# A change to a kernel

A Trainium2 kernel in raw Bass. Each change is traced through the code before it is run; then its result is given, and at the end why.

## The inputs

From the reference program:

~~~python
kernel_name = 'mk_dlrm_tower_d1_rec_r8_8f3510'
~~~

The reference program's inputs, by name, type and shape:

~~~text
dense_ctx: float32 [1024, 16]
ids: int32 [1024, 32]
tbl_0: float32 [1000, 32]
tbl_1: float32 [125000, 32]
tbl_2: float32 [125000, 32]
tbl_3: float32 [12500, 32]
tbl_4: float32 [12500, 32]
tbl_5: float32 [1000, 32]
tbl_6: float32 [1000, 32]
tbl_7: float32 [1250, 32]
tbl_8: float32 [12500, 32]
tbl_9: float32 [12500, 32]
tbl_10: float32 [12500, 32]
tbl_11: float32 [1000, 32]
tbl_12: float32 [12500, 32]
tbl_13: float32 [1000, 32]
tbl_14: float32 [1000, 32]
tbl_15: float32 [12500, 32]
tbl_16: float32 [125000, 32]
tbl_17: float32 [1250, 32]
tbl_18: float32 [125000, 32]
tbl_19: float32 [1250, 32]
tbl_20: float32 [1250, 32]
tbl_21: float32 [12500, 32]
tbl_22: float32 [1000, 32]
tbl_23: float32 [12500, 32]
tbl_24: float32 [1000, 32]
tbl_25: float32 [1250, 32]
tbl_26: float32 [125000, 32]
tbl_27: float32 [1000, 32]
tbl_28: float32 [125000, 32]
tbl_29: float32 [1250, 32]
tbl_30: float32 [1250, 32]
tbl_31: float32 [1250, 32]
W_top1: float32 [272, 512]
b_top1: float32 [512]
W_top2: float32 [512, 256]
b_top2: float32 [256]
W_top3: float32 [256, 1]
L0_rec_filter_0: float32 [1, 1024, 128]
L0_rec_filter_1: float32 [1, 4096, 128]
~~~

## The kernel

This version passes the check below. Lines that stand in the diff are not repeated here, as marked.

~~~python
from contextlib import ExitStack
import numpy as np
import concourse.bass as bass
from concourse import mybir
ALU = mybir.AluOpType
ACT = mybir.ActivationFunctionType
AX = mybir.AxisListType
F32 = mybir.dt.float32
F32R = mybir.dt.float32r
I32 = mybir.dt.int32
P = 128
B, F, D, N = 1024, 32, 32, 128
GROUPS = B // P
CPG = 8
DPC = D // CPG
COLS = DPC * P
CHUNKS = GROUPS * CPG
# ... lines 18 to 32 stand in the diff
    if s < HEAD:
        return s + PER - HEAD
    k, j = divmod(s - HEAD, PER)
    return j + 2 if k == LAST else j
def decode(s):
    j = place(s)
# ... lines 39 to 89 stand in the diff
        zsum = sb("zsum", [P, 2, B])
        wt1_sb = sb("wt1_sb", [P, 2, H1])
        wt1d_sb = sb("wt1d_sb", [DENSE, H1])
        wt2_sb = sb("wt2_sb", [P, H1 // P, H2])
        wt3_sb = sb("wt3_sb", [P, H2 // P])
        bt1_sb = sb("bt1_sb", [P, H1 // P])
# ... lines 96 to 110 stand in the diff
        y_sb = ring[0:1, 6 * 512:8 * 512]
        ids_in, f1_in, f0_in, const_in, tower_in = (
# ... lines 113 to 141 stand in the diff
            sp.dma_start(wt3_sb[:], wt3).then_inc(tower_in, 16)
# ... lines 143 to 148 stand in the diff
        @block.gpsimd
        def _(pool):
            def load_ids(g):
                nc.gpsimd.tensor_copy(ids_now[:], ids_sb[:, g, :] if isinstance(g, int)
                                      else ids_sb[:, bass.ds(g, 1), :].rearrange("p a f -> p (a f)")
                                      ).then_inc(ids_ready, 1)
                pool.wait_ge(ids_ready, g + 1)
            def gather(f):
# ... lines 157 to 188 stand in the diff
                        gather(f)
            pool.wait_ge(ids_in, 16)
# ... lines 191 to 225 stand in the diff
            def store_e4(c):
                act.wait_ge(e4_spread, c + 1)
                nc.scalar.activation(e4[:], misc[:], ACT.Copy).then_inc(e4_ready, 1)
            def round_16(c):
                act.wait_ge(p16_ready, c + 1)
# ... lines 231 to 280 stand in the diff
            relu_c0(0, 0)
            for s in range(2, HEAD):
                round_step(s, static)
                if s == 3:
                    store_est(1, 1)
                if s == 5:
                    store_e4(1)
            with act.Fori(0, (CHUNKS - 2) // 2) as i:
                iteration(0, i)
# ... lines 290 to 302 stand in the diff
                    if half:
                        act.wait_ge(y_sum, 1)
                    nc.scalar.activation(h2[:, m], acc1[:, m], ACT.Relu,
                                         bias=bt2_sb[:, m:m + 1]).then_inc(h2_ready, 1)
                act.wait_ge(y_sum, half + 1)
                nc.scalar.activation(y_sb[:, 512 * half:512 * (half + 1)], acc0[0:1, :],
                                     ACT.Copy).then_inc(y_ready, 1)
        @block.vector
        def _(dve):
            def product(s, n):
                layer, c, item = decode(s)
# ... lines 314 to 339 stand in the diff
                    dve.wait_ge(x16_ready, c)
                nc.vector.tensor_tensor(p16[:], misc[:], e4[:], ALU.mult).then_inc(p16_ready, 1)
            def lo_16(c):
                dve.wait_ge(x16_hi, c + 1)
                nc.vector.tensor_tensor(x16[F:2 * F], p16[F:2 * F], x16[F:2 * F].bitcast(F32),
                                        ALU.subtract).then_inc(x16_ready, 1)
            def zslice(layer, g):
# ... lines 347 to 356 stand in the diff
                z = zslice(1, g)
                nc.vector.scalar_tensor_tensor(out=z, in0=acc1[:, parity], scalar=0.0, in1=z,
                                               op0=ALU.max, op1=ALU.add).then_inc(z1_added, 1)
            def iteration(k, base=None):
# ... lines 361 to 382 stand in the diff
            dve.wait_ge(split_hi, 1)
            nc.vector.tensor_tensor(f16[2 * F:3 * F], w0a_raw[2 * F:3 * F, 4, :],
                                    f16[2 * F:3 * F].bitcast(F32), ALU.subtract).then_inc(split_lo, 1)
            nc.vector.memset(f16[3 * F:4 * F].bitcast(F32), 0.0).then_inc(split_lo, 1)
            dve.wait_ge(split_hi, 2)
            nc.vector.tensor_tensor(f0l[:], w0a_raw[:, 0:4, :], f0h[:].bitcast(F32),
                                    ALU.subtract).then_inc(split_lo, 1)
            dve.wait_ge(split_hi, 3)
            nc.vector.tensor_tensor(f1l[:], w1_raw, f1h[:].bitcast(F32),
                                    ALU.subtract).then_inc(split_lo, 1)
            dve.wait_ge(consts_ready, 2)
# ... lines 394 to 410 stand in the diff
                iteration(1, i)
# ... lines 412 to 419 stand in the diff
            for half in range(2):
                for layer in range(2):
                    gs = slice(half * GROUPS // 2, (half + 1) * GROUPS // 2)
                    nc.vector.tensor_reduce(
                        zsum[:, layer, 512 * half:512 * (half + 1)].rearrange("p (g b) -> p g b", b=P),
                        zacc[:, layer, gs, :].rearrange("p g (d b) -> p g b d", b=P),
                        AX.X, ALU.add).then_inc(z_ready, 1)
        @block.tensor
# ... lines 428 to 464 stand in the diff
                pe.matmul(acc0[:], f16[:], x16[:], start=False, stop=True).then_inc(acc0_done, 1)
            def turn(c):
                pe.wait_ge(staged, c + 1)
# ... lines 468 to 474 stand in the diff
                pe.wait_ge(est_ready, c + 1)
                pe.matmul(misc[:], shift[:, 5], est[:, parity], start=True,
                          stop=True).then_inc(e4_spread, 1)
# ... lines 478 to 484 stand in the diff
                    products(s, n)
# ... lines 486 to 503 stand in the diff
            products(1, static)
            products_16(0)
            for s in range(2, 2 + AHEAD):
                spread_step(s, static)
            for s in range(2, HEAD):
                if s == 3:
                    turn(1)
                if s == 5:
                    spread_e4(1, 1)
                spread_step(s + AHEAD, static)
                products(s, static)
            with pe.Fori(0, (CHUNKS - 2) // 2) as i:
                iteration(0, i)
# ... lines 517 to 523 stand in the diff
                for m in range(H1 // P):
# ... lines 525 to 531 stand in the diff
                              stop=True).then_inc(h1_sum, 1)
                for m in range(H2 // P):
                    if half:
                        pe.wait_ge(h2_ready, m + 1)
                    for t in range(H1 // P):
                        if m == 0:
                            pe.wait_ge(h1_ready, 4 * half + t + 1)
                        mm = pe.matmul(acc1[:, m], wt2_sb[:, t, m * P:(m + 1) * P], h1[:, t],
                                       start=(t == 0), stop=(t == H1 // P - 1))
                    mm.then_inc(h2_sum, 1)
                if half:
                    pe.wait_ge(y_ready, 1)
                for t in range(H2 // P):
                    pe.wait_ge(h2_ready, 2 * half + t + 1)
                    mm = pe.matmul(acc0[0:1, :], wt3_sb[:, t:t + 1], h2[:, t],
# ... lines 547 to 562 stand in the diff
    from concourse.bass_utils import run_bass_kernel_spmd
    x = {k: np.asarray(v) for k, v in inputs.items()}
    f0 = x["L0_rec_filter_0"][0].reshape(F, F, N)
    f = np.arange(F)
    w0a = np.zeros((P, 5, N), np.float32)
    w0b = np.zeros((P, 4, N), np.float32)
    for s in range(16):
        r = slice((s % 4) * F, (s % 4 + 1) * F)
        w0a[r, s // 4] = f0[f, (f + s) % F]
        if s:
# ... lines 573 to 579 stand in the diff
        "dense_t": np.ascontiguousarray(x["dense_ctx"].T),
        "wt1": x["W_top1"][:2 * N], "wt1d": x["W_top1"][2 * N:], "wt2": x["W_top2"],
        "wt3": np.ascontiguousarray(x["W_top3"].reshape(H2 // P, P).T),
        "bt1": np.ascontiguousarray(x["b_top1"].reshape(H1 // P, P).T),
        "bt2": np.ascontiguousarray(x["b_top2"].reshape(H2 // P, P).T),
    }
    arrays = {f"in_{k}": np.ascontiguousarray(v) for k, v in arrays.items()}
    nc = bacc.Bacc("TRN2", target_bir_lowering=False, num_devices=1)
    ap = {k: nc.dram_tensor(k, v.shape, mybir.dt.from_np(v.dtype), kind="ExternalInput").ap()
          for k, v in arrays.items()}
    out = nc.dram_tensor("out", (B,), F32, kind="ExternalOutput").ap()
    build(nc, [ap[f"in_tbl_{i}"] for i in range(F)], ap["in_ids"], ap["in_w0a"], ap["in_w0b"],
          ap["in_w1"], ap["in_consts"], ap["in_dense_t"], ap["in_wt1"], ap["in_wt1d"], ap["in_wt2"],
          ap["in_wt3"], ap["in_bt1"], ap["in_bt2"], out)
    r = run_bass_kernel_spmd(nc, [arrays], core_ids=[0])
    return r.results[0]["out"].reshape(B, 1)
~~~

## The check

Each version is built for the chip and then run in the instruction-level simulator with its race detector on. The run must end, and the outputs must be finite and agree with the reference within bounds. A version can fail by a data race, a semaphore race, a deadlock, NaN or inf, wrong values, a read of memory that it has not written, or a refusal by the build. The simulator fills memory that was never written with NaN and refuses most reads of bytes that still belong to an earlier tile.

## Change 1, to the kernel above

~~~diff
--- before.py
+++ after.py
@@ -18,15 +18,18 @@
 LAST = CHUNKS - 1
 TILES0 = 4
 DENSE, H1, H2 = 16, 512, 256
-PAIRS = F // 2
-HALF = PAIRS // 2
+HPT, MPT = 4, 32
+HG, MG = F // HPT, N // MPT
+PAIRS = HG * MG // 2
+EARLY, LATE = 4, 12
 PER = 2 + PAIRS
-HEAD = 2 + HALF
+HEAD = 2 + EARLY
 STEPS = CHUNKS * PER
 AHEAD = 4
 DELTA = 2
-SPREADS, PRODS, HIS, LOS = 2, 4, 6, 4
-DVE_SUBS = (1, 4, 6, 9, 12, 14, 17)
+BANKS, PRODS, HIS, LOS = 4, 6, 4, 4
+POOL, DVE, FULL = range(3)
+KIND = [{"P": POOL, "D": DVE, "F": FULL}[x] for x in "PDPFPFPDFPPFPDFPFP"]
 def place(s):
     if s < 2:
         return s
@@ -39,51 +42,73 @@
     k = -1 if s < HEAD else (s - HEAD) // PER
     if j < 2:
         return 0, k + 1, j
-    if j < 2 + HALF:
-        return 1, k, j - 2 + HALF
-    return 1, k + 1, j - 2 - HALF
-def on_dve(s):
-    return place(s) in DVE_SUBS
-DVE_PER = len(DVE_SUBS)
-POOL_PER = PER - DVE_PER
-DVE_BEFORE = [0]
+    if j < 2 + LATE:
+        return 1, k, j - 2 + EARLY
+    return 1, k + 1, j - 2 - LATE
+def kind(s):
+    return KIND[place(s)]
+BEFORE = [[0, 0, 0]]
 for _s in range(STEPS):
-    DVE_BEFORE.append(DVE_BEFORE[-1] + on_dve(_s))
-def dve_before(s):
-    return DVE_BEFORE[s]
-def pool_before(s):
-    return s - DVE_BEFORE[s]
+    BEFORE.append([c + (kind(_s) == x) for x, c in enumerate(BEFORE[-1])])
+RATE = [KIND.count(x) for x in range(3)]
+SPLIT_RATE = RATE[POOL] + RATE[DVE]
+def before(s, x):
+    return BEFORE[s][x]
+def split_before(s):
+    return BEFORE[s][POOL] + BEFORE[s][DVE]
+def split_step(i):
+    s = i
+    while split_before(s + 1) <= i:
+        s += 1
+    return s
+BANK, FREED = [], []
+_last, _n = {}, 0
+for _s in range(STEPS):
+    _layer, _, _item = decode(_s)
+    _w = 2 if _layer == 0 else 1
+    if _layer == 1 and _item % 2:
+        BANK.append(BANK[-1])
+        FREED.append(None)
+    else:
+        BANK.append(_n % BANKS)
+        FREED.append(max((_last.get((_n + x) % BANKS, -1) for x in range(_w))))
+        _n += _w
+    for _x in range(_w):
+        _last[BANK[-1] + _x] = _s
 def last_step(chunk):
-    return HEAD + PER * chunk + (1 if chunk < LAST else -1) + HALF
+    return HEAD + PER * chunk + (1 if chunk < LAST else -1) + LATE
+FULL_ITEMS = [(j - 2 + EARLY if j < 2 + LATE else j - 2 - LATE) for j in range(2, PER) if KIND[j] == FULL]
 def build(nc, tables, ids, w0a, w0b, w1, consts, dense_t, wt1, wt1d, wt2, wt3, bt1, bt2, out):
     with ExitStack() as ctx:
         def sb(name, shape, dt=F32):
             return ctx.enter_context(nc.sbuf_tensor(name, shape, dt))
         def sem(name):
             return ctx.enter_context(nc.semaphore(name))
-        spread = ctx.enter_context(nc.psum_tensor("spread", [P, SPREADS, 2, COLS], F32))
+        espread = ctx.enter_context(nc.psum_tensor("espread", [P, BANKS, COLS], F32))
         acc1 = ctx.enter_context(nc.psum_tensor("acc1", [P, 2, COLS], F32))
         acc0 = ctx.enter_context(nc.psum_tensor("acc0", [P, COLS], F32))
         misc = ctx.enter_context(nc.psum_tensor("misc", [P, COLS], F32))
         prod = sb("prod", [P, PRODS, 2, COLS])
         hi = sb("hi", [P, HIS, 2, COLS], F32R)
         lo = sb("lo", [P, LOS, 2, COLS], F32R)
-        f1h = sb("f1h", [P, F, N], F32R)
-        f1l = sb("f1l", [P, F, N], F32R)
+        f1h = sb("f1h", [P, HG * MG, N], F32R)
+        f1l = sb("f1l", [P, HG * MG, N], F32R)
+        f1 = sb("f1", [P, len(FULL_ITEMS), 2, N])
         f0h = sb("f0h", [P, TILES0, N], F32R)
         f0l = sb("f0l", [P, TILES0, N], F32R)
         f16 = sb("f16", [P, N], F32R)
-        pick = sb("pick", [P, F, P], F32R)
+        pick = sb("pick", [P, HG, P], F32R)
         shift = sb("shift", [P, 6, P], F32R)
         ident = sb("ident", [P, P])
         ids_sb = sb("ids_sb", [P, GROUPS, F], I32)
         ids_now = sb("ids_now", [P, F], I32)
         rows = sb("rows", [P, F, D])
-        emb = sb("emb", [P, 2 * CPG, DPC, 2 * F], F32R)
-        stage = sb("stage", [P, DPC, 2, 2 * F])
+        emb = sb("emb", [P, 2, F, D])
+        stage = sb("stage", [P, DPC, 4, F], F32R)
         est = sb("est", [P, 2, COLS], F32R)
         e4 = sb("e4", [P, COLS])
-        c0 = sb("c0", [P, 2, COLS])
+        c0 = sb("c0", [P, COLS])
+        cspread = sb("cspread", [P, 2, MG, COLS])
         p16 = sb("p16", [P, COLS])
         x16 = sb("x16", [P, COLS], F32R)
         zacc = sb("zacc", [P, 2, GROUPS, COLS])
@@ -96,15 +121,15 @@
         bt2_sb = sb("bt2_sb", [P, H2 // P])
         dense_sb = sb("dense_sb", [DENSE, B])
         raw = zacc[:].rearrange("p a g c -> p (a g c)")
-        w1_raw = raw[:, 0:F * N].rearrange("p (h n) -> p h n", n=N)
+        w1_raw = raw[:, 0:HG * MG * N].rearrange("p (t n) -> p t n", n=N)
         at = F * N
         w0a_raw = raw[:, at:at + 5 * N].rearrange("p (t n) -> p t n", n=N)
         at += 5 * N
         w0b_raw = raw[:, at:at + 4 * N].rearrange("p (t n) -> p t n", n=N)
         at += 4 * N
-        pick_raw = raw[:, at:at + F]
-        at += F
-        shift_raw = raw[:, at:at + 6 * P].rearrange("p (t n) -> p t n", n=P)
+        const_raw = raw[:, at:at + (HG + 6) * P]
+        pick_raw = const_raw[:, 0:HG * P].rearrange("p (t n) -> p t n", n=P)
+        shift_raw = const_raw[:, HG * P:].rearrange("p (t n) -> p t n", n=P)
         ring = prod[:].rearrange("p a b c -> p (a b c)")
         h1 = ring[:, 0:4 * 512].rearrange("p (m c) -> p m c", c=512)
         h2 = ring[:, 4 * 512:6 * 512].rearrange("p (m c) -> p m c", c=512)
@@ -113,29 +138,38 @@
             sem(x) for x in ("ids_in", "f1_in", "f0_in", "const_in", "tower_in"))
         split_hi, f0_sum, split_lo, consts_ready, cleared = (
             sem(x) for x in ("split_hi", "f0_sum", "split_lo", "consts_ready", "cleared"))
-        ids_ready, gathered, emb_hi, emb_ready = (
-            sem(x) for x in ("ids_ready", "gathered", "emb_hi", "emb_ready"))
-        staged, turned, est_ready, e4_spread, e4_ready = (
-            sem(x) for x in ("staged", "turned", "est_ready", "e4_spread", "e4_ready"))
+        ids_ready, gathered, emb_ready = (sem(x) for x in ("ids_ready", "gathered", "emb_ready"))
+        stage_zero, stage_hi, staged, turned, est_ready, e4_spread, e4_ready = (
+            sem(x) for x in ("stage_zero", "stage_hi", "staged", "turned", "est_ready", "e4_spread", "e4_ready"))
         spread_ready, prod_ready, hi_ready, lo_pool, lo_dve, step_done = (
             sem(x) for x in ("spread_ready", "prod_ready", "hi_ready", "lo_pool", "lo_dve", "step_done"))
         s16_spread, p16_ready, x16_hi, x16_ready, acc0_done, c0_ready = (
             sem(x) for x in ("s16_spread", "p16_ready", "x16_hi", "x16_ready", "acc0_done", "c0_ready"))
+        cspread_in = [sem("cspread_in_even"), sem("cspread_in_odd")]
         z0_added, z1_added, z_ready = (sem(x) for x in ("z0_added", "z1_added", "z_ready"))
         h1_sum, h1_ready, h2_sum, h2_ready, y_sum, y_ready, stored = (
             sem(x) for x in ("h1_sum", "h1_ready", "h2_sum", "h2_ready", "y_sum", "y_ready", "stored"))
+        CSPREAD = 16 * MG * HPT
+        TOWER_IN = 16 * (len(FULL_ITEMS) + 7)
         def two(ap):
             return ap.unsqueeze(1).to_broadcast([P, 2, COLS])
+        def emb_chunk(c):
+            g = c // CPG
+            if isinstance(c, int):
+                return emb[:, g % 2, :, c % CPG * DPC:(c % CPG + 1) * DPC].rearrange("p f d -> p d f")
+            return emb[:, bass.ds(g % 2, 1), :, bass.ds((c % CPG) * DPC, DPC)].rearrange(
+                "p a f d -> p d (a f)")
         block = ctx.enter_context(nc.Block())
         @block.sync
         def _(sp):
             sp.dma_start(ids_sb[:], ids.rearrange("(g p) f -> p g f", p=P)).then_inc(ids_in, 16)
-            sp.dma_start(raw[:, F * N + 9 * N:F * N + 9 * N + F + 6 * P],
-                         consts[:, 0:F + 6 * P]).then_inc(const_in, 16)
-            sp.dma_start(ident[:], consts[:, F + 6 * P:]).then_inc(const_in, 16)
+            sp.dma_start(const_raw, consts[:, 0:(HG + 6) * P]).then_inc(const_in, 16)
+            sp.dma_start(ident[:], consts[:, (HG + 6) * P:]).then_inc(const_in, 16)
             sp.dma_start(w0a_raw, w0a).then_inc(f0_in, 16)
             sp.dma_start(w0b_raw, w0b).then_inc(f0_in, 16)
             sp.dma_start(w1_raw, w1).then_inc(f1_in, 16)
+            for i, item in enumerate(FULL_ITEMS):
+                sp.dma_start(f1[:, i], w1[:, 2 * item:2 * item + 2]).then_inc(tower_in, 16)
             sp.dma_start(wt1_sb[:], wt1.rearrange("(t p) n -> p t n", p=P)).then_inc(tower_in, 16)
             sp.dma_start(wt1d_sb[:], wt1d).then_inc(tower_in, 16)
             sp.dma_start(wt2_sb[:], wt2.rearrange("(t p) n -> p t n", p=P)).then_inc(tower_in, 16)
@@ -143,6 +177,21 @@
             sp.dma_start(bt1_sb[:], bt1).then_inc(tower_in, 16)
             sp.dma_start(bt2_sb[:], bt2).then_inc(tower_in, 16)
             sp.dma_start(dense_sb[:], dense_t).then_inc(tower_in, 16)
+            def spread_c0(ready, parity, used):
+                sp.wait_ge(c0_ready, ready)
+                if used is not None:
+                    sp.wait_ge(prod_ready, used)
+                for mg in range(MG):
+                    for r in range(HPT):
+                        sp.dma_start(cspread[MPT * r:MPT * (r + 1), parity, mg, :],
+                                     c0[MPT * mg:MPT * (mg + 1), :]).then_inc(cspread_in[parity], 16)
+            spread_c0(1, 0, None)
+            spread_c0(2, 1, None)
+            with sp.Fori(0, (CHUNKS - 2) // 2) as i:
+                counts = [(sp.snap(i * 2 + c + 1), sp.snap(i * (2 * PER) + last_step(c - 2) + 1))
+                          for c in (2, 3)]
+                for parity, (ready, used) in enumerate(counts):
+                    spread_c0(ready, parity, used)
             sp.wait_ge(y_ready, 2)
             sp.dma_start(out.unsqueeze(0), y_sb).then_inc(stored, 16)
             sp.wait_ge(stored, 16)
@@ -157,32 +206,25 @@
                 nc.gpsimd.indirect_dma_start(
                     rows[:, f, :], None, tables[f],
                     bass.IndirectOffsetOnAxis(ap=ids_now[:, f:f + 1], axis=0)).then_inc(gathered, 16)
-            def split_rows(g, parity, first=False):
+            def keep_rows(g, parity):
                 pool.wait_ge(gathered, (g + 1) * (16 * F))
-                if not first:
+                if not (isinstance(g, int) and g < 2):
                     pool.wait_ge(staged, (g - 1) * CPG)
-                src = rows[:].rearrange("p f d -> p d f")
-                if isinstance(parity, int):
-                    half = emb[:, CPG * parity:CPG * (parity + 1), :, :]
-                else:
-                    half = emb[:, bass.ds(parity * CPG, CPG), :, :]
-                half = half.rearrange("p c d x -> p (c d) x")
-                nc.gpsimd.tensor_copy(half[:, :, 0:F], src).then_inc(emb_hi, 1)
-                pool.wait_ge(emb_hi, g + 1)
-                nc.gpsimd.tensor_tensor(half[:, :, F:2 * F], src, half[:, :, 0:F].bitcast(F32),
-                                        ALU.subtract).then_inc(emb_ready, 1)
-                pool.wait_ge(emb_ready, g + 1)
+                half = emb[:, parity] if isinstance(parity, int) else \
+                    emb[:, bass.ds(parity, 1)].rearrange("p a f d -> p (a f) d")
+                nc.gpsimd.dma_start(half, rows[:]).then_inc(emb_ready, 16)
             def sub(s, base=None, per=0):
                 def n(rate, const):
                     return const if base is None else base * (rate * per) + const
-                pool.wait_ge(hi_ready, n(PER, s + 1))
-                if s >= LOS:
-                    pool.wait_ge(step_done, n(PER, s + 1 - LOS))
-                nc.gpsimd.tensor_tensor(lo[:, s % LOS], prod[:, s % PRODS],
-                                        hi[:, s % HIS].bitcast(F32), ALU.subtract).then_inc(lo_pool, 1)
+                i = split_before(s)
+                pool.wait_ge(hi_ready, n(SPLIT_RATE, i + 1))
+                if i >= LOS:
+                    pool.wait_ge(step_done, n(PER, split_step(i - LOS) + 1))
+                nc.gpsimd.tensor_tensor(lo[:, i % LOS], prod[:, s % PRODS],
+                                        hi[:, i % HIS].bitcast(F32), ALU.subtract).then_inc(lo_pool, 1)
             def iteration(k, fields, base=None, per=0):
-                js = range(HALF if k == LAST else PER)
-                mine = [s for s in (HEAD + k * PER + j for j in js) if not on_dve(s)]
+                js = range(LATE if k == LAST else PER)
+                mine = [s for s in (HEAD + k * PER + j for j in js) if kind(s) == POOL]
                 for i, s in enumerate(mine):
                     sub(s, base, per)
                     for f in fields[len(fields) * i // len(mine):len(fields) * (i + 1) // len(mine)]:
@@ -191,35 +233,33 @@
             load_ids(0)
             for f in range(F):
                 gather(f)
-            split_rows(0, 0, first=True)
+            keep_rows(0, 0)
+            pool.wait_ge(emb_ready, 16)
             load_ids(1)
             for s in range(HEAD):
-                if not on_dve(s):
+                if kind(s) == POOL:
                     sub(s)
-            for k in range(6):
-                iteration(k, range(6 * k, min(6 * k + 6, F)))
-            split_rows(1, 1, first=True)
+            for k in range(5):
+                iteration(k, range(F * k // 5, F * (k + 1) // 5))
+            keep_rows(1, 1)
+            iteration(5, range(0))
             with pool.Fori(0, GROUPS - 2) as i:
+                pool.wait_ge(emb_ready, i * 16 + 32)
                 load_ids(i + 2)
                 for m in range(CPG):
-                    fields = range(5 * m, min(5 * m + 5, F))
-                    iteration(6 + m, fields, i, CPG)
-                split_rows(i + 2, i % 2)
+                    iteration(6 + m, range(F * m // 7, F * (m + 1) // 7) if m < 7 else range(0), i, CPG)
+                    if m == 6:
+                        keep_rows(i + 2, i % 2)
             for k in range(6 + CPG * (GROUPS - 2), CHUNKS):
                 iteration(k, range(0))
         @block.scalar
         def _(act):
-            def stage_chunk(c, ring_at, group):
-                act.wait_ge(emb_ready, group + 1)
-                if not (isinstance(c, int) and c == 0):
+            def stage_chunk(c):
+                static = isinstance(c, int)
+                act.wait_ge(emb_ready, (c // CPG + 1) * 16)
+                if not (static and c == 0):
                     act.wait_ge(turned, c)
-                src = emb[:].bitcast(F32).rearrange("p a d x -> p (a d x)")
-                size = DPC * 2 * F
-                src = (src[:, bass.ds(ring_at * size, size)] if not isinstance(ring_at, int)
-                       else src[:, ring_at * size:(ring_at + 1) * size])
-                src = src.rearrange("p (d x) -> p d x", d=DPC)
-                nc.scalar.activation(stage[:], src.unsqueeze(2).to_broadcast([P, DPC, 2, 2 * F]),
-                                     ACT.Copy).then_inc(staged, 1)
+                nc.scalar.activation(stage[:, :, 0, :], emb_chunk(c), ACT.Copy).then_inc(stage_hi, 1)
             def store_est(c, parity):
                 act.wait_ge(turned, c + 1)
                 nc.scalar.activation(est[:, parity], misc[:], ACT.Copy).then_inc(est_ready, 1)
@@ -231,50 +271,52 @@
                 if not (isinstance(c, int) and c == 0):
                     act.wait_ge(acc0_done, c)
                 nc.scalar.activation(x16[:], p16[:], ACT.Copy).then_inc(x16_hi, 1)
-            def relu_c0(c, parity, used=None):
+            def relu_c0(c, parity):
                 act.wait_ge(acc0_done, c + 1)
-                if used is not None:
-                    act.wait_ge(prod_ready, used)
-                nc.scalar.activation(c0[:, parity], acc0[:], ACT.Relu).then_inc(c0_ready, 1)
+                if not (isinstance(c, int) and c == 0):
+                    act.wait_ge(z0_added, c + 1)
+                    act.wait_ge(cspread_in[1 - parity], ((c - 1) // 2 + 1) * (16 * MG * HPT))
+                nc.scalar.activation(c0[:], acc0[:], ACT.Relu).then_inc(c0_ready, 1)
             def round_step(s, n):
+                if kind(s) == FULL:
+                    return
+                i = split_before(s)
                 act.wait_ge(prod_ready, n(PER, s + 1))
-                if s >= HIS:
-                    act.wait_ge(step_done, n(PER, s + 1 - HIS))
-                nc.scalar.activation(hi[:, s % HIS], prod[:, s % PRODS], ACT.Copy).then_inc(hi_ready, 1)
+                if i >= HIS:
+                    act.wait_ge(step_done, n(PER, split_step(i - HIS) + 1))
+                nc.scalar.activation(hi[:, i % HIS], prod[:, s % PRODS], ACT.Copy).then_inc(hi_ready, 1)
             def iteration(k, base=None):
                 def n(rate, const):
                     return const if base is None else base * (rate * 2) + const
-                for j in range(HALF if k == LAST else PER):
+                for j in range(LATE if k == LAST else PER):
                     s = HEAD + k * PER + j
                     round_step(s, n)
                     j = place(s)
                     if j == 2 and k < LAST:
                         round_16(n(1, k + 1))
-                    if j == 5 and k + 2 < CHUNKS:
-                        c = n(1, k + 2)
-                        stage_chunk(c, c % (2 * CPG), c // CPG)
+                    if j == 7 and k + 2 < CHUNKS:
+                        stage_chunk(n(1, k + 2))
                     if j == 6 and k < LAST:
-                        relu_c0(n(1, k + 1), (k + 1) % 2, n(PER, last_step(k - 1) + 1))
-                    if j == 9 and k + 2 < CHUNKS:
+                        relu_c0(n(1, k + 1), (k + 1) % 2)
+                    if j == 12 and k + 2 < CHUNKS:
                         store_est(n(1, k + 2), k % 2)
-                    if j == 12 and k + 2 < CHUNKS:
+                    if j == 15 and k + 2 < CHUNKS:
                         store_e4(n(1, k + 2))
             def static(rate, const):
                 return const
             act.wait_ge(const_in, 32)
             nc.scalar.activation(shift[:], shift_raw, ACT.Copy).then_inc(consts_ready, 1)
-            nc.scalar.activation(pick[:], pick_raw.unsqueeze(2).to_broadcast([P, F, P]),
-                                 ACT.Copy).then_inc(consts_ready, 1)
+            nc.scalar.activation(pick[:], pick_raw, ACT.Copy).then_inc(consts_ready, 1)
             act.wait_ge(f0_in, 32)
             nc.scalar.activation(f16[:], w0a_raw[:, 4, :], ACT.Copy).then_inc(split_hi, 1)
             act.wait_ge(f0_sum, 1)
             nc.scalar.activation(f0h[:], w0a_raw[:, 0:4, :], ACT.Copy).then_inc(split_hi, 1)
             act.wait_ge(f1_in, 16)
             nc.scalar.activation(f1h[:], w1_raw, ACT.Copy).then_inc(split_hi, 1)
-            stage_chunk(0, 0, 0)
+            stage_chunk(0)
             store_est(0, 0)
             store_e4(0)
-            stage_chunk(1, 1, 0)
+            stage_chunk(1)
             round_step(0, static)
             round_step(1, static)
             round_16(0)
@@ -290,13 +332,13 @@
                 iteration(1, i)
             iteration(LAST - 1)
             iteration(LAST)
-            act.wait_ge(tower_in, 16 * 7)
+            act.wait_ge(tower_in, TOWER_IN)
             for half in range(2):
                 for m in range(H1 // P):
                     act.wait_ge(h1_sum, 4 * half + m + 1)
                     if half:
                         act.wait_ge(h2_sum, 2)
-                    nc.scalar.activation(h1[:, m], spread[:, m // 2, m % 2], ACT.Relu,
+                    nc.scalar.activation(h1[:, m], espread[:, m], ACT.Relu,
                                          bias=bt1_sb[:, m:m + 1]).then_inc(h1_ready, 1)
                 for m in range(H2 // P):
                     act.wait_ge(h2_sum, 2 * half + m + 1)
@@ -314,26 +356,33 @@
                 dve.wait_ge(spread_ready, n(PER, s + 1))
                 if s >= PRODS:
                     old = s - PRODS
-                    if on_dve(old):
-                        dve.wait_ge(lo_dve, n(DVE_PER, dve_before(old) + 1))
-                    else:
-                        dve.wait_ge(lo_pool, n(POOL_PER, pool_before(old) + 1))
+                    used, rate = {POOL: (lo_pool, RATE[POOL]), DVE: (lo_dve, RATE[DVE]),
+                                  FULL: (step_done, PER)}[kind(old)]
+                    count = old if kind(old) == FULL else before(old, kind(old))
+                    dve.wait_ge(used, n(rate, count + 1))
                 if layer == 0:
                     if item == 0:
                         dve.wait_ge(e4_ready, n(1, c + 1))
-                    other = e4[:]
+                    a, b = espread[:, BANK[s]:BANK[s] + 2], two(e4[:])
                 else:
                     if item == 0:
-                        dve.wait_ge(c0_ready, n(1, c + 1))
-                    other = c0[:, c % 2]
-                nc.vector.tensor_tensor(prod[:, s % PRODS], spread[:, s % SPREADS], two(other),
-                                        ALU.mult).then_inc(prod_ready, 1)
+                        dve.wait_ge(cspread_in[c % 2], n(CSPREAD // 2, CSPREAD * (c // 2 + 1)))
+                    mg = 2 * (item % 2)
+                    a, b = two(espread[:, BANK[s]]), cspread[:, c % 2, mg:mg + 2]
+                nc.vector.tensor_tensor(prod[:, s % PRODS], a, b, ALU.mult).then_inc(prod_ready, 1)
             def sub(s, n):
-                dve.wait_ge(hi_ready, n(PER, s + 1))
-                if s >= LOS:
-                    dve.wait_ge(step_done, n(PER, s + 1 - LOS))
-                nc.vector.tensor_tensor(lo[:, s % LOS], prod[:, s % PRODS],
-                                        hi[:, s % HIS].bitcast(F32), ALU.subtract).then_inc(lo_dve, 1)
+                if kind(s) != DVE:
+                    return
+                i = split_before(s)
+                dve.wait_ge(hi_ready, n(SPLIT_RATE, i + 1))
+                if i >= LOS:
+                    dve.wait_ge(step_done, n(PER, split_step(i - LOS) + 1))
+                nc.vector.tensor_tensor(lo[:, i % LOS], prod[:, s % PRODS],
+                                        hi[:, i % HIS].bitcast(F32), ALU.subtract).then_inc(lo_dve, 1)
+            def stage_lo(c):
+                dve.wait_ge(stage_hi, c + 1)
+                nc.vector.tensor_tensor(stage[:, :, 1, :], emb_chunk(c), stage[:, :, 0, :].bitcast(F32),
+                                        ALU.subtract).then_inc(staged, 1)
             def product_16(c):
                 dve.wait_ge(s16_spread, c + 1)
                 if not (isinstance(c, int) and c == 0):
@@ -347,10 +396,11 @@
                 if isinstance(g, int):
                     return zacc[:, layer, g, :]
                 return zacc[:, layer, bass.ds(g, 1), :].rearrange("p a c -> p (a c)")
-            def add_z0(c, parity, g):
+            def add_z0(c, g):
+                dve.wait_ge(c0_ready, c + 1)
                 dve.wait_ge(z0_added, c + 1)
                 z = zslice(0, g)
-                nc.vector.tensor_tensor(z, c0[:, parity], z, ALU.add).then_inc(z0_added, 1)
+                nc.vector.tensor_tensor(z, c0[:], z, ALU.add).then_inc(z0_added, 1)
             def add_z1(c, parity, g, done):
                 dve.wait_ge(step_done, done)
                 dve.wait_ge(z1_added, c + 1)
@@ -361,22 +411,24 @@
                 def n(rate, const):
                     return const if base is None else base * (rate * 2) + const
                 c = n(1, k)
-                for j in range(HALF if k == LAST else PER):
+                for j in range(LATE if k == LAST else PER):
                     s = HEAD + k * PER + j
                     product(s, n)
-                    if on_dve(s - DELTA):
-                        sub(s - DELTA, n)
+                    sub(s - DELTA, n)
                     j = place(s)
                     if j == 2 and k < LAST:
                         product_16(n(1, k + 1))
                     if j == 4 and k < LAST:
                         lo_16(n(1, k + 1))
-                    if j == 7:
-                        add_z0(c, k % 2, c // CPG)
-                    if j == 15:
+                    if j == 9 and k < LAST:
+                        add_z0(n(1, k + 1), n(1, k + 1) // CPG)
+                    if j == 11 and k + 2 < CHUNKS:
+                        stage_lo(n(1, k + 2))
+                    if j == 17:
                         add_z1(c, k % 2, c // CPG, n(PER, last_step(k) + 1))
             def static(rate, const):
                 return const
+            nc.vector.memset(stage[:, :, 2:4, :].bitcast(F32), 0.0).then_inc(stage_zero, 1)
             dve.wait_ge(f0_in, 32)
             nc.vector.tensor_tensor(w0a_raw[:, 0:4, :], w0a_raw[:, 0:4, :], w0b_raw,
                                     ALU.add).then_inc(f0_sum, 1)
@@ -394,17 +446,18 @@
             dve.wait_ge(split_lo, 4)
             nc.vector.memset(zacc[:, 0], 0.0).then_inc(z0_added, 1)
             nc.vector.memset(zacc[:, 1], 0.0).then_inc(z1_added, 1)
+            stage_lo(0)
             product(0, static)
             product(1, static)
             product_16(0)
-            if on_dve(0):
-                sub(0, static)
-            if on_dve(1):
-                sub(1, static)
+            sub(0, static)
+            sub(1, static)
             lo_16(0)
+            add_z0(0, 0)
+            stage_lo(1)
             for s in range(2, HEAD):
                 product(s, static)
-                if s - DELTA >= 2 and on_dve(s - DELTA):
+                if s - DELTA >= 2:
                     sub(s - DELTA, static)
             with dve.Fori(0, (CHUNKS - 2) // 2) as i:
                 iteration(0, i)
@@ -412,8 +465,7 @@
             iteration(LAST - 1)
             iteration(LAST)
             for s in range(STEPS - DELTA, STEPS):
-                if on_dve(s):
-                    sub(s, static)
+                sub(s, static)
             add_z1(LAST, LAST % 2, GROUPS - 1, STEPS)
             dve.wait_ge(z0_added, CHUNKS + 1)
             dve.wait_ge(z1_added, CHUNKS + 1)
@@ -428,37 +480,49 @@
         def _(pe):
             def spread_step(s, n):
                 layer, c, item = decode(s)
-                if s >= SPREADS:
-                    pe.wait_ge(prod_ready, n(PER, s + 1 - SPREADS))
+                if FREED[s] is None:
+                    return
+                if FREED[s] >= 0:
+                    pe.wait_ge(prod_ready, n(PER, FREED[s] + 1))
                 if layer == 0 and item == 0:
                     pe.wait_ge(est_ready, n(1, c + 1))
-                for i in range(2):
-                    lhs = shift[:, 2 * item + i] if layer == 0 else pick[:, 2 * item + i]
-                    mm = pe.matmul(spread[:, s % SPREADS, i], lhs, est[:, c % 2], start=True, stop=True)
-                mm.then_inc(spread_ready, 1)
+                if layer == 0:
+                    pe.matmul(espread[:, BANK[s]], shift[:, 2 * item], est[:, c % 2],
+                              start=True, stop=True)
+                    pe.matmul(espread[:, BANK[s] + 1], shift[:, 2 * item + 1], est[:, c % 2],
+                              start=True, stop=True).then_inc(spread_ready, 1)
+                else:
+                    pe.matmul(espread[:, BANK[s]], pick[:, item // 2], est[:, c % 2],
+                              start=True, stop=True).then_inc(spread_ready, 2)
                 if layer == 0 and item == 1:
                     pe.wait_ge(e4_ready, n(1, c + 1))
                     pe.matmul(misc[:], shift[:, 4], est[:, c % 2], start=True,
                               stop=True).then_inc(s16_spread, 1)
             def products(s, n):
                 layer, c, item = decode(s)
-                if on_dve(s):
-                    pe.wait_ge(lo_dve, n(DVE_PER, dve_before(s) + 1))
+                x = kind(s)
+                if x == FULL:
+                    pe.wait_ge(prod_ready, n(PER, s + 1))
                 else:
-                    pe.wait_ge(lo_pool, n(POOL_PER, pool_before(s) + 1))
+                    pe.wait_ge(lo_dve if x == DVE else lo_pool, n(RATE[x], before(s, x) + 1))
                 if layer == 0 and item == 0 and not (s < HEAD):
                     pe.wait_ge(c0_ready, n(1, c))
                 if layer == 1 and item == 0 and not (s < HEAD):
                     pe.wait_ge(z1_added, n(1, c))
                 wh, wl = (f0h, f0l) if layer == 0 else (f1h, f1l)
                 acc = acc0[:] if layer == 0 else acc1[:, c % 2]
+                q = split_before(s)
                 for i in range(2):
                     w = 2 * item + i
-                    h, l = hi[:, s % HIS, i], lo[:, s % LOS, i]
+                    stop = layer == 1 and w == HG * MG - 1
+                    if x == FULL:
+                        mm = pe.matmul(acc, f1[:, FULL_ITEMS.index(item), i], prod[:, s % PRODS, i],
+                                       start=(w == 0), stop=stop)
+                        continue
+                    h, l = hi[:, q % HIS, i], lo[:, q % LOS, i]
                     pe.matmul(acc, wl[:, w], h, start=(w == 0), stop=False)
                     pe.matmul(acc, wh[:, w], l, start=False, stop=False)
-                    mm = pe.matmul(acc, wh[:, w], h, start=False,
-                                   stop=(layer == 1 and w == F - 1))
+                    mm = pe.matmul(acc, wh[:, w], h, start=False, stop=stop)
                 mm.then_inc(step_done, 1)
             def products_16(c):
                 pe.wait_ge(x16_ready, c + 1)
@@ -468,7 +532,7 @@
                 if not (isinstance(c, int) and c == 0):
                     pe.wait_ge(p16_ready, c)
                 for d in range(DPC):
-                    src = stage[:, d].rearrange("p r x -> p (r x)")
+                    src = stage[:, d].bitcast(F32).rearrange("p r x -> p (r x)")
                     t = pe.transpose(misc[:, d * P:(d + 1) * P], src, ident[:])
                 t.then_inc(turned, 1)
             def spread_e4(c, parity):
@@ -478,7 +542,7 @@
             def iteration(k, base=None):
                 def n(rate, const):
                     return const if base is None else base * (rate * 2) + const
-                for j in range(HALF if k == LAST else PER):
+                for j in range(LATE if k == LAST else PER):
                     s = HEAD + k * PER + j
                     if s + AHEAD < STEPS:
                         spread_step(s + AHEAD, n)
@@ -486,18 +550,20 @@
                     j = place(s)
                     if j == 2 and k < LAST:
                         products_16(n(1, k + 1))
-                    if j == 5 and k + 2 < CHUNKS:
+                    if j == 8 and k + 2 < CHUNKS:
                         turn(n(1, k + 2))
-                    if j == 8 and k + 2 < CHUNKS:
+                    if j == 11 and k + 2 < CHUNKS:
                         spread_e4(n(1, k + 2), k % 2)
             def static(rate, const):
                 return const
             pe.wait_ge(const_in, 32)
             pe.wait_ge(consts_ready, 2)
+            pe.wait_ge(stage_zero, 1)
             turn(0)
             spread_e4(0, 0)
             spread_step(0, static)
             spread_step(1, static)
+            pe.wait_ge(tower_in, TOWER_IN)
             pe.wait_ge(split_hi, 3)
             pe.wait_ge(split_lo, 4)
             products(0, static)
@@ -517,7 +583,7 @@
                 iteration(1, i)
             iteration(LAST - 1)
             iteration(LAST)
-            pe.wait_ge(tower_in, 16 * 7)
+            pe.wait_ge(tower_in, TOWER_IN)
             for half in range(2):
                 cols = slice(512 * half, 512 * (half + 1))
                 pe.wait_ge(z_ready, 2 * half + 2)
@@ -525,7 +591,7 @@
                     ms = slice(m * P, (m + 1) * P)
                     if half:
                         pe.wait_ge(h1_ready, m + 1)
-                    o = spread[:, m // 2, m % 2]
+                    o = espread[:, m]
                     pe.matmul(o, wt1_sb[:, 0, ms], zsum[:, 0, cols], start=True, stop=False)
                     pe.matmul(o, wt1_sb[:, 1, ms], zsum[:, 1, cols], start=False, stop=False)
                     pe.matmul(o, wt1d_sb[:, ms], dense_sb[:, cols], start=False,
@@ -547,16 +613,14 @@
                                    start=(t == 0), stop=(t == H2 // P - 1))
                 mm.then_inc(y_sum, 1)
 def layout_constants():
-    k = np.arange(P)
-    out = np.zeros((P, F + 7 * P), np.float32)
-    half = k < 2 * F
-    out[:, :F] = (k[:, None] % F == np.arange(F)[None, :]) & half[:, None]
-    col = np.arange(P)
-    for t in range(6):
-        s = 4 * t + col // F if t < 4 else np.full(P, 16 if t == 4 else 0)
-        src = (col % F + s) % F
-        out[:, F + t * P:F + (t + 1) * P] = (k[:, None] % F == src[None, :]) & half[:, None]
-    out[:, F + 6 * P:] = np.eye(P)
+    k, col = np.arange(P), np.arange(P)
+    takes = [HPT * hg + col // MPT for hg in range(HG)]
+    takes += [(col % F + 4 * t + col // F) % F for t in range(TILES0)]
+    takes += [(col % F + 16) % F, col % F]
+    out = np.zeros((P, (HG + 7) * P), np.float32)
+    for t, f in enumerate(takes):
+        out[:, t * P:(t + 1) * P] = (k[:, None] % F == f[None, :]) & (k[:, None] < 2 * F)
+    out[:, (HG + 6) * P:] = np.eye(P)
     return out
 def kernel(**inputs):
     import concourse.bacc as bacc
@@ -573,7 +637,8 @@
             w0b[r, s // 4] = f0[(f + s) % F, f]
     for r in range(4):
         w0a[r * F:(r + 1) * F, 4] = f0[f, (f + 16) % F]
-    w1 = np.ascontiguousarray(x["L0_rec_filter_1"][0].reshape(F, N, N).transpose(1, 0, 2))
+    w1 = x["L0_rec_filter_1"][0].reshape(HG, HPT, MG, MPT, N).transpose(1, 3, 0, 2, 4)
+    w1 = w1.reshape(P, HG * MG, N)
     arrays = {f"tbl_{i}": x[f"tbl_{i}"] for i in range(F)}
     arrays |= {
         "ids": x["ids"], "w0a": w0a, "w0b": w0b, "w1": w1, "consts": layout_constants(),
~~~

### Trace

1. The diff, in order.
 - Constants: EARLY/LATE = 4/12, HEAD = 2 + EARLY, BANKS 4, PRODS 6, HIS and LOS 4, and the KIND string. `AHEAD = 4` is an unchanged line.
 - Tables: `kind`, `BEFORE`, `split_before`, `split_step`, BANK, FREED, FULL_ITEMS.
 - Buffers: `espread` (4 PSUM banks), f1, smaller pick and emb, four-part stage, single c0, new cspread.
 - Raw staging: `const_raw`.
 - Semaphores: stage_zero, stage_hi, a cspread_in pair; emb_hi removed.
 - SP: f1 loads and `spread_c0` DMAs.
 - Pool: `keep_rows` by DMA, sub only for POOL steps.
 - ACT: stage_chunk, relu_c0, round_step and moved j positions.
 - DVE: product, sub, stage_lo, add_z0.
 - PE: spread_step, products with FULL, turn bitcast, a tower_in wait.
 - Host: constants and w1 layout.

2. Sizes. HG = 8, MG = 4, so PAIRS = 16, PER = 18 and HEAD = 6. CHUNKS = 64 and STEPS = 1152. The KIND string has 18 letters: 9 P, 3 D, 6 F. F stands at j = 3, 5, 8, 11, 14, 16, which gives FULL_ITEMS = [5, 7, 10, 13, 0, 2]. PSUM is 4 + 2 + 1 + 1 = 8 banks, which is all of them. SBUF per partition changes by f1 +6 KiB, cspread +16, prod +8, hi −8, pick −12, emb −8, c0 −2, in all 0. The raw region ends at 4096 + 640 + 512 + 1792 = 7040 of 8192 elements. Space closes.

3. Layer 1 layout. Is tile w = 2·item + i consistent? `pick[:, item // 2]` puts field 4·hg + p//32 on partition p, and cspread partition 32r + l holds `c0[MPT * mg:...]`, row 32·mg + l. The host transpose `(1, 3, 0, 2, 4)` gives partition (r, l) and tile (hg, mg). The three agree.

4. Banks. s=0 takes banks 0-1, s=1 takes 2-3, s=2/3 share 0, s=4/5 share 1, s=6 takes 2-3, s=7 takes 0-1. A period uses 4 + 8 = 12 banks, a multiple of 4, so a layer 0 pair never wraps. FREED[6] = 1 and FREED[24] = 19 are both 5 back, so the loop form `n(PER, FREED[s] + 1)` holds. A layer 1 pair gets `then_inc(spread_ready, 2)` once, so the count still reaches s+1 for each product. This closes.

5. cspread. Sixteen DMAs share one semaphore per parity. Could a later chunk's increments satisfy an earlier wait? `spread_c0` for chunk c waits `prod_ready` past the last product of c−2, and the first product of c−2 waited for all 256 increments. The next set begins only after the full count. `relu_c0` waits z0_added and the other parity's full count before overwriting c0, and these cover both readers.

6. Start-up, by engine. Pool gathers, copies rows to emb, and raises emb_ready to 16. ACT: constants, splits, `stage_chunk(0)`. DVE: `stage_lo(0)` raises staged to 1. PE: `turn(0)` raises turned to 1. ACT: `store_est(0, 0)` raises est_ready to 1. PE: `spread_e4(0, 0)`, then `spread_step(0)` and `(1)`. ACT: `store_e4(0)`, `stage_chunk(1)` (turned ≥ 1 holds), `round_step(0)` and `(1)`. DVE: products 0 and 1, product_16(0), sub(1) (KIND[1] is D), lo_16(0). Pool: sub(0). PE: products 0 and 1, products_16(0). ACT: relu_c0(0). DVE: add_z0(0), stage_lo(1), so staged = 2. SP: the first spread_c0. Everything so far is satisfiable.

7. The PE head loop is unchanged while HEAD shrank. The lines are
 `for s in range(2, 2 + AHEAD): spread_step(s, static)`, then
 `for s in range(2, HEAD): if s == 3: turn(1)`, `if s == 5: spread_e4(1, 1)`, `spread_step(s + AHEAD, static)`, `products(s, static)`.
 The first loop issues steps 2 to 5, all layer 1 of chunk 0. In the second loop, s = 2 passes no `if` and calls spread_step(6). What is step 6? `place(6)`: s is not below HEAD = 6, so divmod(0, 18) = (0, 0) and j = 0. `decode(6)` gives k = 0 and `return 0, k + 1, j`, that is layer 0, chunk 1, item 0.

8. Its waits: FREED[6] = 1, so prod_ready ≥ 2, which is met. Then `if layer == 0 and item == 0: pe.wait_ge(est_ready, n(1, c + 1))` asks est_ready ≥ 2. The only increment is in store_est, and `store_est(1, 1)` stands in ACT's head loop at s == 3, after round_step(3). It begins with `act.wait_ge(turned, c + 1)`, turned ≥ 2. The second increment of turned comes from `turn(1)`, which PE reaches only at s == 3, behind the blocked spread_step(6). The semaphore wait is on PE's own in-order stream.

9. Question: could another call raise est_ready or turned first? The calls in the ACT prelude are `store_est(0, 0)` alone. The other call is in `iteration`, after the head. PE's prelude has `turn(0)` alone; its iteration calls come later too. The reordering of weight loads that the Trainium skill's TensorE page describes, LDWEIGHTS ahead of matmuls, does not move a later transpose past this wait, since matmuls stay in program order. No way out appears.

10. Check against the older constants: HEAD was 2 + 8 = 10, so layer 0 of chunk 1 was step 10, spread at s = 6, after turn(1) at s = 3. With HEAD = 6 it moves to s = 2, ahead of it. In steady state the order is sound: turn(k+2) at j = 8, and the spread of that chunk's j = 0 step is issued at j = 14.

11. How far do the others run? DVE can finish products 2 to 5: cspread_in[0] reaches 256, spread_ready reaches 6, and PRODS = 6 leaves slots free. It then enters the loop and waits spread_ready ≥ 7 for product(6). ACT skips round_step(2), since KIND[14] is F, does round_step(3), and stops at turned ≥ 2. Pool can do sub(3) and sub(5) only as hi_ready allows. PE stays on est_ready. Every engine stops.

12. Remaining places. In `products`, FULL uses fp32 f1 with fp32 prod, and step_done guards the prod slot. f1 is loaded before `pe.wait_ge(tower_in, TOWER_IN)` with TOWER_IN = 16·13, matching 6 + 7 DMAs. stage parts 2 and 3 are zeroed, and stage_zero is waited before turn(0). keep_rows' DMA is waited by emb_ready before rows is gathered into again. No operand breaks a stated engine rule.

13. Weighing. The one fault found is the wait cycle between PE and ACT: PE waits est_ready 2, ACT waits turned 2, and turn(1) is behind PE's wait. It holds on every schedule and arises before the first loop iteration; no earlier race or bad read was found in the start-up traced. The forecast is a deadlock.

Verdict before the run: it deadlocks (chance of passing: 3 in 100).

### Result

The version deadlocked.

~~~text
DeadlockException: Deadlock detected!
simulate(): machine quiescent with 21 timeline(s) still parked — deadlock:
  Core 0: PE waits for ACT, ACT waits for PE.
  The program has branches, so an instruction said to be still to come may never run.
  Core 0: PE is stuck at I-2407 (Matmult, kernel.py:490): est_ready (Sem117) is 1 and must be >= 2. ACT I-1472 (Activation, kernel.py:265) would add 1, but ACT is stuck at it; 2 more instructions would add to it.
  Core 0: ACT is stuck at I-1472 (Activation, kernel.py:265): turned (Sem116) is 1 and must be >=
~~~

## Trying a fix

Steps 7 and 8 found it: PE waits for `est_ready` 2, ACT for `turned` 2, each at 1. The repair must place `turn(1)` before `spread_step(6)`. `spread_e4(1, 1)` has the same slip: it follows `spread_step(7)`, which needs `e4_ready` 2.

~~~diff
--- before.py
+++ after.py
@@ -573,7 +573,7 @@
                 spread_step(s, static)
             for s in range(2, HEAD):
+                if s == 2:
+                    turn(1)
                 if s == 3:
-                    turn(1)
-                if s == 5:
                     spread_e4(1, 1)
                 spread_step(s + AHEAD, static)
~~~

With steps 2 to 5 already spread, DVE can reach `prod_ready` 6, so ACT passes both `store_est(1, 1)` and `store_e4(1)` without PE's later products. `turn(1)` still waits for `p16_ready` 1 before reusing `misc`, and `spread_e4(1, 1)` for `est_ready` 2. No count or buffer changes. The remaining risk is a second fault in the loop or the tail, which the hang hid; the waits followed there close, so a pass is likely. Chance of passing: 85 in 100.

The patched version passed the check.

The run confirms that the patched version ends and meets the check; it was not run on a chip. The patch cures the fault by order alone: it adds no wait and gives up no part of the change. The two moves ran together, so the run does not prove the need for `spread_e4(1, 1)` at s = 3; that rests on the printed order.

## Why change 1 failed

The rule comes from the code and the message: an in-order engine cannot wait for a signal that depends on its own later instruction. With the former HEAD of 10, step 11 was spread at s = 7, after `spread_e4(1, 1)` at s = 5. The Trainium skill's TensorE page keeps matmuls in program order and its PSUM page makes ScalarE strict FIFO, so a chip would hang too.

The trace in hindsight. Steps 7 and 8 decided it. The recounts of steps 2, 4 and 12 hold: FREED[6] = 1 and FREED[24] = 19, 13 tower transfers, and an SBUF change of 0. Step 10 compared the old and new heads for `turn(1)` only, and the trace missed the same slip at `spread_e4(1, 1)`, which the first cycle hides. Step 5's reasoning on the cspread counts in the loop lay beyond the deadlock; the patched version ran through those waits and passed.

To carry over. When a change alters a software pipeline's prologue or its look-ahead, recompute which step each look-ahead call now issues. Follow each count that the call waits for back through the engines that raise it: any instruction of that chain on the waiting engine itself must stand before the wait.
